# A change to a kernel

A Trainium2 kernel in raw Bass. Each change is traced through the code before it is run; then its result is given, and at the end why.

## The inputs

From the reference program:

~~~python
kernel_name = 'mk_seq_postln_d2_jaxref_r8_6058c7'
~~~

The reference program's inputs, by name, type and shape:

~~~text
L0_attn_resid: float32 [2, 2048, 128]
L0_attn_norm_w: float32 [128]
L0_attn_skip_w: float32 [256, 128]
L0_attn_in_w: float32 [256, 128]
L0_attn_conv_w: float32 [256, 1, 4]
L0_attn_conv_b: float32 [256]
L0_attn_Wd1: float32 [64, 256]
L0_attn_Wd2_w: float32 [256, 64]
L0_attn_Wd2_b: float32 [256]
L0_attn_WB: float32 [16, 256]
L0_attn_WC: float32 [16, 256]
L0_attn_A_log: float32 [256, 16]
L0_attn_W_D: float32 [256]
L0_attn_out_w: float32 [128, 256]
L0_ffn_weight: float32 [128, 128]
L0_ffn_bias: float32 [128]
L0_ffn_delta_w: float32 [128, 4]
L0_ffn_delta_act: float32 [1]
L1_attn_ln_gamma: float32 [128]
L1_attn_ln_beta: float32 [128]
L1_attn_Wq: float32 [128, 1024]
L1_attn_Wk: float32 [128, 1024]
L1_attn_Wv: float32 [128, 1024]
L1_attn_Wo: float32 [1024, 128]
L1_ffn_router_w: float32 [128, 8]
L1_ffn_router_b: float32 [8]
L1_ffn_sw1: float32 [128, 256]
L1_ffn_sb1: float32 [256]
L1_ffn_sw2: float32 [256, 128]
L1_ffn_sb2: float32 [128]
L1_ffn_rw1: float32 [8, 128, 256]
L1_ffn_rb1: float32 [8, 256]
L1_ffn_rw2: float32 [8, 256, 128]
L1_ffn_rb2: float32 [8, 128]
~~~

## The kernel

This version passes the check below. Parts that the changes do not touch are left out, as marked.

~~~python
from contextlib import ExitStack
import numpy as np
import concourse.bass as bass
from concourse import mybir
F32 = mybir.dt.float32
F32R = mybir.dt.float32r
BF16 = mybir.dt.bfloat16
U32 = mybir.dt.uint32
ALU = mybir.AluOpType
ACT = mybir.ActivationFunctionType
X_AXIS = mybir.AxisListType.X
P = 128
BANK = 512
BATCH, SEQ, D = 2, 2048, 128
TILES = SEQ // P
CHUNKS = SEQ // BANK
TPC = BANK // P
E, N, DDELTA, TAPS = 256, 16, 64, 4
EH = E // P
# ... lines 20 to 25 stand in the diff
PAIRS = HEADS // 2
EXPERTS, HID = 8, 256
HH = HID // P
EPS = 1e-5
EXP_LN = "natural_log_exp_and_others"
LN2 = float(np.log(2.0))
ROUND = float(1.5 * 2 ** 23)
def spread(ap, *dims):
    out = ap
    for _ in dims:
        out = out.unsqueeze(len(out.shape))
    return out.to_broadcast(list(ap.shape) + list(dims))
def sem_range(sems):
    return range(min(s.num for s in sems), max(s.num for s in sems) + 1)
class Phase:
    def __init__(self, nc):
        self.nc, self.ctx, self.sems = nc, ExitStack(), []
    def __enter__(self):
        self.ctx.__enter__()
        return self
    def __exit__(self, *a):
        return self.ctx.__exit__(*a)
    def sbuf(self, name, shape, dt=F32):
        return self.ctx.enter_context(self.nc.sbuf_tensor(name, shape, dt))
    def sem(self, name):
        s = self.ctx.enter_context(self.nc.semaphore(name))
        self.sems.append(s)
        return s
class Steps:
    def __init__(self, engine, sem):
        self.engine, self.sem, self.n = engine, sem, 0
    def mark(self, ins):
        self.n += 1
        ins.then_inc(self.sem, 1)
    def wait(self):
        self.engine.wait_ge(self.sem, self.n)
    def link(self, ins):
        self.mark(ins)
        self.wait()
def layer_norm_dve(nc, dve, st, x, tiles, tmp, stat, centred, squared, var_ready, rstd_rough, turn):
    mean, ss, y, t = (stat[:, i, 0:tiles] for i in range(4))
    st.link(nc.vector.reduce_sum(mean, x, X_AXIS))
    st.link(nc.vector.tensor_scalar(mean, mean, 1.0 / D, None, ALU.mult))
    nc.vector.tensor_tensor(x, x, spread(mean, D), ALU.subtract).then_inc(centred, 1)
    dve.wait_ge(squared, turn)
    st.link(nc.vector.reduce_sum(ss, tmp, X_AXIS))
    nc.vector.tensor_scalar(ss, ss, 1.0 / D, EPS, ALU.mult, ALU.add).then_inc(var_ready, 1)
    dve.wait_ge(rstd_rough, turn)
    newton(nc, st, y, ss, t)
    st.link(nc.vector.tensor_tensor(x, x, spread(y, D), ALU.mult))
def newton(nc, st, y, v, t):
    st.link(nc.vector.tensor_tensor(t, y, y, ALU.mult))
    st.link(nc.vector.tensor_tensor(t, t, v, ALU.mult))
    st.link(nc.vector.tensor_scalar(t, t, -0.5, 1.5, ALU.mult, ALU.add))
    st.link(nc.vector.tensor_tensor(y, y, t, ALU.mult))
def layer_norm_act(nc, act, st, x, tiles, tmp, stat, centred, squared, var_ready, rstd_rough, turn):
    ss, y = stat[:, 1, 0:tiles], stat[:, 2, 0:tiles]
    act.wait_ge(centred, turn)
    nc.scalar.activation(tmp, x, ACT.Square).then_inc(squared, 1)
    act.wait_ge(var_ready, turn)
    st.link(nc.scalar.activation(y, ss, ACT.Ln))
    nc.scalar.activation(y, y, ACT.Exp, scale=-0.5).then_inc(rstd_rough, 1)
def fp4_quantise(nc, st, x, blocks, amax, pow2, scale, gain, xs, pw, q, width=QBLOCK):
    st.link(nc.vector.tensor_reduce(amax, x, X_AXIS, ALU.max, apply_absolute_value=True))
    st.link(nc.vector.tensor_scalar(pow2, amax, 1e-30, None, ALU.max))
    st.link(nc.vector.tensor_scalar(pow2.bitcast(U32), pow2.bitcast(U32), 0x7F800000, None, ALU.bitwise_and))
    st.link(nc.vector.tensor_scalar(amax, amax, 0.0, None, ALU.is_equal))
    st.link(nc.vector.scalar_tensor_tensor(pow2, pow2, 0.25, amax, ALU.mult, ALU.add))
    st.link(nc.vector.tensor_tensor(scale, pow2, gain, ALU.mult))
    st.link(nc.vector.reciprocal(amax, scale))
    st.link(nc.vector.tensor_tensor(xs, x, spread(amax, width), ALU.mult))
    st.link(nc.vector.tensor_scalar(xs, xs, 6.0, -6.0, ALU.min, ALU.max))
    st.link(nc.vector.tensor_scalar(pw.bitcast(U32), xs.bitcast(U32), 0x7F800000, None, ALU.bitwise_and))
    st.link(nc.vector.tensor_scalar(pw, pw, 1.0, 4.0, ALU.max, ALU.min))
    st.link(nc.vector.scalar_tensor_tensor(xs, pw, 0.5 * ROUND, xs, ALU.mult, ALU.add))
    st.link(nc.vector.scalar_tensor_tensor(q, pw, -0.5 * ROUND, xs, ALU.mult, ALU.add))
def build(nc, ins, out):
    x_mid = [nc.dram_tensor(f"x_mid_{i}", (BATCH, SEQ, D), F32, kind="Internal").ap() for i in range(2)]
    with Phase(nc) as ph:
        ident = ph.sbuf("ident", [P, P])
        ident_bf = ph.sbuf("ident_bf", [P, P], BF16)
        ones = ph.sbuf("ones", [P, P])
        psum = ph.ctx.enter_context(nc.psum_tensor("psum", [P, 8 * BANK], F32))
# ... lines 109 to 130 left out
def phase1(nc, ins, x_out, ident, ident_bf, ones, psum):
    with Phase(nc) as ph:
# ... lines 133 to 142 left out
        w_d = ph.sbuf("w_d", [P, EH])
        decay = ph.sbuf("decay", [P, EH, N])
        pick = ph.sbuf("pick", [64, 2 * N, P], F32R)
# ... lines 146 to 156 left out
        with Phase(nc) as su, nc.Block() as block:
            pick_f = su.sbuf("pick_f", [64, 2 * N, P])
# ... lines 159 to 161 left out
            loads = [
# ... lines 163 to 168 left out
                (w_d[:], ins["W_D"]),
# ... lines 170 to 175 left out
            ] + [(bcd_wT[:, :, (2 * r + j) * N:(2 * r + j + 1) * N], ins[w].rearrange("(h p) n -> p h n", p=P))
                 for r in range(2) for j, w in enumerate(("WBT", "WCT"))]
            @block.sync
            def _(sp):
                for dst, src in loads:
                    sp.dma_start(dst, src).then_inc(weights, 16)
                sp.wait_ge(weights, 16 * len(loads))
            @block.gpsimd
            def _(pool):
                nc.gpsimd.memset(pick_f[:], 0.0).then_inc(memset, 1)
                pool.wait_ge(memset, 1)
                for r in range(2):
                    nc.gpsimd.affine_select(out=pick_f[:], in_=pick_f[:], compare_op=ALU.not_equal, fill=1.0,
                                            base=-2 * N * r, pattern=[[-1, 2 * N], [0, P]],
# ... lines 190 to 200 left out
            def _(dve):
                st = Steps(dve, step)
                dve.wait_ge(picked, 2)
                st.link(nc.vector.tensor_copy(pick[:], pick_f[:]))
                dve.wait_ge(act_done, 5)
                st.link(nc.vector.tensor_scalar(decay[:], decay[:], -1.0, None, ALU.mult))
                for k in range(TAPS):
                    st.link(nc.vector.tensor_tensor(tap_wT[:, k, :], in_wT[:], conv_rows[:, k, :], ALU.mult))
# ... lines 209 to 212 left out
                st.link(nc.vector.tensor_scalar(wq_small[:, 2, :], wq_small[:, 2, :], gain_act[:, 0:1], None, ALU.mult))
                nc.vector.tensor_tensor(view[0], blocks, spread(wq_small[:, 2, :], QBLOCK),
                                        ALU.mult).then_inc(w_quantised, 1)
# ... lines 216 to 230 left out
        xcT = ph.sbuf("xcT", [P, EH, SEQ])
        gate = ph.sbuf("gate", [P, EH, SEQ])
        delta = ph.sbuf("delta", [P, EH, SEQ])
        dx = ph.sbuf("dx", [P, EH, SEQ])
        bc = ph.sbuf("bc", [64, SEQ], F32R)
        carry = ph.sbuf("carry", [P, N, EH])
# ... lines 237 to 240 left out
def mixer_inputs(nc, ph, ins, b, m):
    resid, work, xnT, xcT, gate, delta, dx, bc = (m[k] for k in "resid work xnT xcT gate delta dx bc".split())
    tap_wT, skip_wT, bcd_wT, d2_wT = (m[k] for k in "tap_wT skip_wT bcd_wT d2_wT".split())
    conv_b, d2_b, norm_w, stat, psum, ident = (m[k] for k in "conv_b d2_b norm_w stat psum ident".split())
    with Phase(nc) as su, nc.Block() as block:
# ... lines 246 to 257 left out
        def _(dve):
# ... lines 259 to 262 left out
            st.link(nc.vector.tensor_tensor(work[:], resid[:], resid[:], ALU.mult))
            st.link(nc.vector.reduce_sum(ss, work[:], X_AXIS))
            nc.vector.tensor_scalar(ss, ss, 1.0 / D, EPS, ALU.mult, ALU.add).then_inc(var_ready, 1)
            dve.wait_ge(rstd_rough, 1)
            newton(nc, st, y, ss, t)
            nc.vector.tensor_tensor(work[:], resid[:], spread(y, D), ALU.mult).then_inc(normed, 1)
            for c in range(CHUNKS):
                dve.wait_ge(turned, c + 1)
                nc.vector.tensor_scalar(xnT[:, TAPS - 1 + c * BANK:TAPS - 1 + (c + 1) * BANK], banks(psum, c),
                                        norm_w[:, 0:1], None, ALU.mult).then_inc(xn_ready, 1)
            for c in range(CHUNKS):
                cols = slice(c * BANK, (c + 1) * BANK)
                dve.wait_ge(bcd_psum, c + 1)
                st.link(nc.vector.tensor_copy(bc[:, cols], banks(psum, 4 + c, parts=64)))
                nc.vector.tensor_tensor(bc[32:64, cols], psum[32:64, (4 + c) * BANK:(5 + c) * BANK],
                                        bc[32:64, cols].bitcast(F32), ALU.subtract).then_inc(bc_done, 1)
            for h in range(EH):
                for c in range(CHUNKS):
                    i = h * CHUNKS + c
                    dve.wait_ge(d2_psum, i + 1)
                    nc.vector.tensor_scalar(delta[:, h, c * BANK:(c + 1) * BANK], banks(psum, i % 4), d2_b[:, h:h + 1],
                                            0.0, ALU.add, ALU.max).then_inc(pos_done, 1)
            dve.wait_ge(soft, 1)
            dve.wait_ge(pos_done, EH * CHUNKS)
            st.link(nc.vector.tensor_tensor(delta[:], delta[:], big[:], ALU.add))
            st.link(nc.vector.tensor_tensor(dx[:], delta[:], xcT[:], ALU.mult))
        @block.scalar
        def _(act):
# ... lines 291 to 293 left out
            st.link(nc.scalar.activation(y, ss, ACT.Ln))
            nc.scalar.activation(y, y, ACT.Exp, scale=-0.5).then_inc(rstd_rough, 1)
            for dst, ready, done in ((xcT, conv_psum, conv_done), (gate, skip_psum, skip_done)):
                for h in range(EH):
                    for c in range(CHUNKS):
                        i = h * CHUNKS + c
                        act.wait_ge(ready, i + 1)
                        bias = conv_b[:, h:h + 1] if dst is xcT else 0.0
                        nc.scalar.activation(dst[:, h, c * BANK:(c + 1) * BANK], banks(psum, 4 * (dst is gate) + i % 4),
                                             ACT.Silu, bias=bias).then_inc(done, 1)
            for c in range(CHUNKS):
                act.wait_ge(bcd_psum, c + 1)
                nc.scalar.copy(delta_hid[64:P, c * BANK:(c + 1) * BANK],
                               psum[64:P, (4 + c) * BANK:(5 + c) * BANK]).then_inc(hid_done, 1)
            for h in range(EH):
                for c in range(CHUNKS):
                    i = h * CHUNKS + c
                    act.wait_ge(pos_done, i + 1)
                    nc.scalar.activation(big[:, h, c * BANK:(c + 1) * BANK], banks(psum, i % 4), ACT.Abs,
                                         bias=d2_b[:, h:h + 1]).then_inc(abs_done, 1)
            act.wait_ge(abs_done, EH * CHUNKS)
            st.link(nc.scalar.activation(big[:], big[:], ACT.Exp, scale=-1.0))
            nc.scalar.activation(big[:], big[:], ACT.Ln, bias=1.0).then_inc(soft, 1)
        @block.tensor
        def _(pe):
            pe.wait_ge(normed, 1)
            for c in range(CHUNKS):
                for j in range(TPC):
                    last = nc.tensor.transpose(psum[:, c * BANK + j * P:c * BANK + (j + 1) * P], work[:, c * TPC + j, :], ident[:])
                last.then_inc(turned, 1)
            pe.wait_ge(xn_ready, CHUNKS + 1)
            for h in range(EH):
                for c in range(CHUNKS):
                    i = h * CHUNKS + c
                    if i >= 4:
                        pe.wait_ge(conv_done, i - 3)
                    for k in range(TAPS):
                        last = nc.tensor.matmul(banks(psum, i % 4), tap_wT[:, k, h * P:(h + 1) * P],
                                                xnT[:, c * BANK + k:c * BANK + k + BANK], start=(k == 0), stop=(k == TAPS - 1))
                    last.then_inc(conv_psum, 1)
            for h in range(EH):
                for c in range(CHUNKS):
                    i = h * CHUNKS + c
                    if i >= 4:
                        pe.wait_ge(skip_done, i - 3)
                    nc.tensor.matmul(banks(psum, 4 + i % 4), skip_wT[:, h * P:(h + 1) * P],
                                     xnT[:, TAPS - 1 + c * BANK:TAPS - 1 + (c + 1) * BANK],
                                     start=True, stop=True).then_inc(skip_psum, 1)
            for c in range(CHUNKS):
                pe.wait_ge(conv_done, EH * CHUNKS)
                pe.wait_ge(skip_done, EH * CHUNKS)
                for h in range(EH):
                    last = nc.tensor.matmul(banks(psum, 4 + c), bcd_wT[:, h, :], xcT[:, h, c * BANK:(c + 1) * BANK],
                                            start=(h == 0), stop=(h == EH - 1))
                last.then_inc(bcd_psum, 1)
            for h in range(EH):
                for c in range(CHUNKS):
                    i = h * CHUNKS + c
                    pe.wait_ge(hid_done, c + 1)
                    if i >= 4:
                        pe.wait_ge(abs_done, i - 3)
                    nc.tensor.matmul(banks(psum, i % 4), d2_wT[64:P, h * P:(h + 1) * P],
                                     delta_hid[64:P, c * BANK:(c + 1) * BANK],
                                     start=True, stop=True).then_inc(d2_psum, 1)
    nc.all_engine_barrier(sems_to_clear=sem_range(su.sems))
def mixer_scan(nc, m):
    xcT, gate, delta, dx, bc, carry, decay, w_d, pick, psum, ident = (
        m[k] for k in "xcT gate delta dx bc carry decay w_d pick psum ident".split())
    b_rep = psum[:, 0:SCAN]
    c_rep = psum[:, SCAN:2 * SCAN]
    y_sum = psum[:, 2 * SCAN:4 * SCAN].rearrange("p (h s) -> p h s", h=EH)
    with Phase(nc) as su:
        c_sb = su.sbuf("c_sb", [P, SLOTS, SCAN])
        a_bar = su.sbuf("a_bar", [P, SLOTS, EH, SCAN])
        fed = su.sbuf("fed", [P, SLOTS, EH, SCAN])
        state = su.sbuf("state", [P, SLOTS, EH, SCAN])
        seen = su.sbuf("seen", [P, SLOTS, EH, SCAN])
        b_psum, c_psum, c_copied, a_ready, fed_ready, scanned, carried, seen_ready, summed, y_read, step = (
            su.sem(s) for s in "b_psum c_psum c_copied a_ready fed_ready scanned carried seen_ready summed y_read step".split())
        items = [(s, n) for s in range(SCANS) for n in range(N)]
# ... lines 374 to 389 stand in the diff
                    if n == 0 and s:
                        pe.wait_ge(y_read, s)
                    for h in range(EH):
                        for k in range(SCAN // BANK):
                            last = nc.tensor.matmul(y_sum[:, h, k * BANK:(k + 1) * BANK], ident[:],
# ... lines 395 to 405 stand in the diff
                    cols = slice(s * SCAN, (s + 1) * SCAN)
                    if i >= SLOTS:
                        act.wait_ge(scanned, i - SLOTS + 1)
                    for h in range(EH):
                        nc.scalar.activation(a_bar[:, i % SLOTS, h, :], delta[:, h, cols], ACT.Exp,
                                             scale=decay[:, h, n:n + 1]).then_inc(a_ready, 1)
                    act.wait_ge(c_psum, i + 1)
                    if i >= SLOTS:
                        act.wait_ge(seen_ready, i - SLOTS + 1)
                    nc.scalar.copy(c_sb[:, i % SLOTS, :], c_rep).then_inc(c_copied, 1)
            @block.vector
            def _(dve):
                st = Steps(dve, step)
                def feed(i):
                    s, n = items[i]
                    dve.wait_ge(b_psum, i + 1)
                    nc.vector.tensor_tensor(fed[:, i % SLOTS], dx[:, :, s * SCAN:(s + 1) * SCAN],
                                            b_rep.unsqueeze(1).to_broadcast([P, EH, SCAN]), ALU.mult).then_inc(fed_ready, 1)
                feed(0)
                for i, (s, n) in enumerate(items):
                    if i + 1 < len(items):
                        if i + 1 >= SLOTS:
                            dve.wait_ge(scanned, i + 2 - SLOTS)
                        feed(i + 1)
                    dve.wait_ge(a_ready, EH * (i + 1))
                    dve.wait_ge(fed_ready, i + 1)
                    if i >= SLOTS:
                        dve.wait_ge(seen_ready, i - SLOTS + 1)
                        dve.wait_ge(carried, i - SLOTS + 1)
                    if s:
                        dve.wait_ge(carried, i - N + 1)
                    for h in range(EH):
                        last = nc.vector.tensor_tensor_scan(state[:, i % SLOTS, h, :], a_bar[:, i % SLOTS, h, :],
                                                            fed[:, i % SLOTS, h, :],
                                                            carry[:, n, h:h + 1] if s else 0.0, ALU.mult, ALU.add)
                        if h < EH - 1:
                            st.mark(last)
                    last.then_inc(scanned, 1)
                    dve.wait_ge(scanned, i + 1)
                    st.wait()
                    nc.vector.tensor_copy(carry[:, n, :].unsqueeze(2), state[:, i % SLOTS, :, SCAN - 1:SCAN]).then_inc(carried, 1)
                    if n == N - 1:
                        cols = slice(s * SCAN, (s + 1) * SCAN)
                        dve.wait_ge(summed, i + 1)
                        for h in range(EH):
                            st.link(nc.vector.scalar_tensor_tensor(dx[:, h, cols], xcT[:, h, cols], w_d[:, h:h + 1],
                                                                   y_sum[:, h, :], ALU.mult, ALU.add))
                        st.link(nc.vector.tensor_tensor(dx[:, :, cols], dx[:, :, cols], gate[:, :, cols], ALU.mult))
                        nc.vector.nop().then_inc(y_read, 1)
            @block.gpsimd
            def _(pool):
                for i, (s, n) in enumerate(items):
                    pool.wait_ge(scanned, i + 1)
                    pool.wait_ge(c_copied, i + 1)
                    if i >= SLOTS:
                        pool.wait_ge(summed, i - SLOTS + 1)
                    nc.gpsimd.tensor_tensor(seen[:, i % SLOTS], state[:, i % SLOTS],
                                            c_sb[:, i % SLOTS, :].unsqueeze(1).to_broadcast([P, EH, SCAN]),
                                            ALU.mult).then_inc(seen_ready, 1)
        nc.all_engine_barrier(sems_to_clear=sem_range(su.sems))
def mixer_output(nc, x_out, b, m):
    resid, work, dx, out_wT, stat, gain_act, ffn_parts, ffn_bias, psum, ident_bf = (
        m[k] for k in "resid work dx out_wT stat gain_act ffn_parts ffn_bias psum ident_bf".split())
    with Phase(nc) as su:
        pw = su.sbuf("pw", [P, TILES, D])
        q = su.sbuf("q", [P, TILES, D])
        qx = su.sbuf("qx", [P, TILES, D], BF16)
        qxT = su.sbuf("qxT", [P, SEQ], BF16)
        small = su.sbuf("small", [P, 3, TILES * NQ])
        projected, step, act_step, centred, squared, var_ready, rstd_rough = (
            su.sem(s) for s in "projected step act_step centred squared var_ready rstd_rough".split())
        quantised, turned, turned_sb, multiplied, stored = (su.sem(s) for s in "quantised turned turned_sb multiplied stored".split())
        norm = (centred, squared, var_ready, rstd_rough)
        with nc.Block() as block:
            @block.tensor
            def _(pe):
                for t in range(TILES):
                    for h in range(EH):
                        last = nc.tensor.matmul(psum[:, t * P:(t + 1) * P], dx[:, h, t * P:(t + 1) * P], out_wT[:, h, :],
                                                start=(h == 0), stop=(h == EH - 1))
                    last.then_inc(projected, 1)
                pe.wait_ge(quantised, 1)
                for c in range(CHUNKS):
                    turn = psum[:, (4 + c) * BANK:(4 + c) * BANK + BANK // 2].bitcast(BF16)
                    for j in range(TPC):
                        last = nc.tensor.transpose(turn[:, j * P:(j + 1) * P], qx[:, c * TPC + j, :], ident_bf[:])
                    last.then_inc(turned, 1)
                for t in range(TILES):
                    pe.wait_ge(turned_sb, t // TPC + 1)
                    for k in range(3):
                        last = nc.tensor.matmul(psum[:, t * P:(t + 1) * P], qxT[:, t * P:(t + 1) * P], ffn_parts[:, k, :],
                                                start=(k == 0), stop=(k == 2))
                    last.then_inc(multiplied, 1)
            @block.vector
            def _(dve):
                st = Steps(dve, step)
                flat = lambda ap: ap.rearrange("p t d -> p (t d)")
                for c in range(CHUNKS):
                    dve.wait_ge(projected, TPC * (c + 1))
                    cols = slice(c * BANK, (c + 1) * BANK)
                    st.link(nc.vector.scalar_tensor_tensor(flat(resid[:])[:, cols], flat(resid[:])[:, cols], 2.0,
                                                           banks(psum, c), ALU.mult, ALU.add))
                layer_norm_dve(nc, dve, st, resid[:], TILES, work[:], stat, *norm, 1)
                cut = lambda ap: ap.rearrange("p t (g w) -> p (t g) w", w=QBLOCK)
                fp4_quantise(nc, st, cut(resid[:]), TILES * NQ, small[:, 0, :], small[:, 1, :], small[:, 2, :],
                             gain_act[:, 0:1].to_broadcast([P, TILES * NQ]), cut(work[:]), cut(pw[:]), cut(q[:]))
                nc.vector.tensor_tensor(cut(qx[:]), cut(q[:]), spread(small[:, 1, :], QBLOCK),
                                        ALU.mult).then_inc(quantised, 1)
                st.link(nc.vector.tensor_tensor(resid[:], resid[:], ffn_bias[:].unsqueeze(1).to_broadcast([P, TILES, D]), ALU.add))
                for c in range(CHUNKS):
                    dve.wait_ge(turned, c + 1)
                    nc.vector.tensor_copy(qxT[:, c * BANK:(c + 1) * BANK],
                                          psum[:, (4 + c) * BANK:(4 + c) * BANK + BANK // 2].bitcast(BF16)).then_inc(turned_sb, 1)
                for c in range(CHUNKS):
                    dve.wait_ge(multiplied, TPC * (c + 1))
                    cols = slice(c * BANK, (c + 1) * BANK)
                    st.link(nc.vector.tensor_tensor(flat(resid[:])[:, cols], flat(resid[:])[:, cols], banks(psum, c), ALU.add))
                layer_norm_dve(nc, dve, st, resid[:], TILES, work[:], stat, *norm, 2)
            @block.scalar
            def _(act):
                st = Steps(act, act_step)
                for turn in (1, 2):
                    layer_norm_act(nc, act, st, resid[:], TILES, work[:], stat, *norm, turn)
        with nc.Block() as block:
            @block.sync
            def _(sp):
                for c in range(CHUNKS):
                    sp.dma_start(tokens(x_out, b, c), resid[:, c * TPC:(c + 1) * TPC, :]).then_inc(stored, 16)
                sp.wait_ge(stored, 16 * CHUNKS)
        nc.all_engine_barrier(sems_to_clear=sem_range(su.sems))
def phase2(nc, ins, x_in, x_out, ident, ident_bf, ones, psum):
    with Phase(nc) as ph:
# ... lines 538 to 549 left out
        common = {k: x for k, x in locals().items() if k not in ("nc", "x_in", "x_out", "ins", "ph")}
        with Phase(nc) as su:
            zero_one = su.sbuf("zero_one", [P, BANK])
            loaded, filled, step = (su.sem(s) for s in ("loaded", "filled", "step"))
            with nc.Block() as block:
# ... lines 555 to 560 left out
                def _(dve):
                    st = Steps(dve, step)
                    st.link(nc.vector.memset(zero_one[:], 0.0))
                    spots = [(s, h, slice(c * BANK, (c + 1) * BANK)) for s in range(2) for h in range(2) for c in range(CHUNKS)]
                    for s, h, cols in spots:
                        spare = slice(64 * (1 - h), 64 * (1 - h) + 64)
                        nc.vector.tensor_copy(k_main[spare, s, h, cols], zero_one[spare, :]).then_inc(filled, 1)
                        nc.vector.tensor_copy(q_main[spare, s, h, cols], zero_one[spare, :]).then_inc(filled, 1)
                    dve.wait_ge(filled, 2 * len(spots))
                    st.link(nc.vector.memset(zero_one[:], 1.0))
                    for s, h, cols in spots:
                        at = 64 * (1 - h)
                        nc.vector.tensor_copy(k_main[at:at + 2, s, h, cols], zero_one[at:at + 2, :]).then_inc(filled, 1)
# ... lines 574 to 581 left out
def attention_input(nc, x_in, b, m):
    xaT, attnT, stat, gamma, beta, psum, ident = (m[k] for k in "xaT attnT stat gamma beta psum ident".split())
    with Phase(nc) as su:
# ... lines 585 to 589 left out
        with nc.Block() as block:
# ... lines 591 to 595 left out
            def _(dve):
# ... lines 597 to 600 left out
                nc.vector.nop().then_inc(normed, 1)
                for c in range(CHUNKS):
                    dve.wait_ge(turned, c + 1)
                    nc.vector.tensor_scalar(xaT[:, c * BANK:(c + 1) * BANK], banks(psum, c), gamma[:, 0:1], beta[:, 0:1],
                                            ALU.mult, ALU.add).then_inc(turned_sb, 1)
# ... lines 606 to 632 left out
def hi(h):
    return slice(64 * h, 64 * h + 64)
def lo(h):
    return slice(64 * (1 - h), 64 * (1 - h) + 64)
def piece(c):
    return slice(c * BANK, (c + 1) * BANK)
# ... lines 639 to 642 left out
def make_shift(nc, st, quarters, maxima, shift):
    st.link(nc.vector.reduce_max(maxima, quarters.rearrange("p (n k) -> p n k", k=CHUNKS), X_AXIS))
    st.link(nc.vector.tensor_scalar(maxima, maxima, -1.0, None, ALU.mult))
    st.link(nc.vector.tensor_copy(shift[:, :, 0], maxima))
    return nc.vector.tensor_tensor(shift[:, :, 1], maxima, shift[:, :, 0], ALU.subtract)
def turn_shift(nc, dst, shift, ident_bf):
    for h in range(2):
        at = 64 * (1 - h)
        for j in range(TPC):
            last = nc.tensor.matmul(dst[at:at + 2, j * P:(j + 1) * P], shift[:, h * TPC + j, :], ident_bf[:],
                                    start=True, stop=True)
    return last
def project(nc, dst, w, xaT, i):
    c = i % CHUNKS
    if i < 2 * CHUNKS:
        return nc.tensor.matmul(dst, w[:, 1 - i // CHUNKS, :], xaT[:, piece(c)], start=True, stop=True)
    for j in range(TPC):
        last = nc.tensor.matmul(dst[:, j * P:(j + 1) * P], xaT[:, (c * TPC + j) * P:(c * TPC + j + 1) * P], w[:, 2, :],
# ... lines 661 to 669 left out
def rest_parts(nc, done, src, main, cross, i):
    c = piece(i % CHUNKS)
    for h in range(2):
        at = lo(h) if i < CHUNKS else hi(h)
        last = nc.vector.tensor_tensor(cross[at, h, c], src[hi(h), :], main[hi(h), h, c].bitcast(F32), ALU.subtract)
        if h == 0:
            last.then_inc(done, 1)
    return last
def attention_first(nc, ins, m):
    xaT, w_qkv, w_o, v, k_main, k_cross, q_main, q_cross, ident_bf, psum = (
        m[k] for k in "xaT w_qkv w_o v k_main k_cross q_main q_cross ident_bf psum".split())
    with Phase(nc) as su:
# ... lines 682 to 690 left out
        with nc.Block() as block:
# ... lines 692 to 718 left out
            def _(act):
# ... lines 720 to 728 left out
                for h in range(2):
                    at = 64 * (1 - h)
                    nc.scalar.copy(qm[at:at + 2, h, piece(0)], shift_bank[at:at + 2, :]).then_inc(shift_read, 1)
# ... lines 732 to 748 left out
def attention_pairs(nc, ins, couple, m):
# ... lines 750 to 754 left out
    for u, (g, kt) in enumerate(units):
        what = BANK7_AT.get(kt)
        if what in ("den", "out") and g:
            uses.append((what, g - 1, u))
        elif what is not None and what not in ("den", "out"):
            uses.append((what, g, u))
    uses += [("den", GC - 1, len(units)), ("out", GC - 1, len(units))]
    at_unit = {u: k for k, (what, g, u) in enumerate(uses) if u < len(units)}
    use_of = {(what, g): k for k, (what, g, u) in enumerate(uses)}
    with Phase(nc) as su:
# ... lines 765 to 785 left out
        with nc.Block() as block:
# ... lines 787 to 801 left out
            def _(pe):
# ... lines 803 to 807 left out
                def scores(u):
# ... lines 809 to 816 left out
                    for h in range(2):
                        dst = s_bank(u)[:, piece(h)]
                        cols = piece(g % CHUNKS)
                        nc.tensor.matmul(dst, km[:, h, kt * P:(kt + 1) * P], qm[:, h, cols], start=True, stop=False)
                        last = nc.tensor.matmul(dst, kc[:, h, kt * P:(kt + 1) * P], qc[:, h, cols], start=False, stop=True)
# ... lines 822 to 832 left out
                def use_bank7(k):
                    what, g, _ = uses[k]
                    if k:
                        pe.wait_ge(bank7_free, k)
                    if what == "den":
# ... lines 838 to 840 left out
                    elif what == "out":
                        pe.wait_ge(o_ready, g + 1)
                        last = nc.tensor.matmul(bank7, w_o[:, g // CHUNKS, :], o_raw[:], start=True, stop=True)
                    elif what == "shift":
                        pe.wait_ge(shift_ready, g + 1)
                        last = turn_shift(nc, bank7, shift, ident_bf)
                    else:
                        w, = buffers(g + CHUNKS, w_qkv)
                        if g % CHUNKS == 0 and what == 0:
                            pe.wait_ge(weights, 64 * (g // CHUNKS + 1))
                        last = project(nc, bank7, w, xaT, 3 * (g % CHUNKS) + what)
# ... lines 852 to 866 left out
            def _(act):
                nc.scalar.preload_act_table_set(EXP_LN)
                def read_bank7(k):
                    what, g, _ = uses[k]
                    if what == "out":
                        return
                    act.wait_ge(bank7_full, k + 1)
                    if what == "den":
# ... lines 875 to 877 left out
                    elif what == "shift":
                        qm, = buffers(g + 1, q_main)
                        for h in range(2):
                            at = 64 * (1 - h)
                            last = nc.scalar.copy(qm[at:at + 2, h, piece((g + 1) % CHUNKS)], bank7[at:at + 2, :])
                            last.then_inc(shift_read, 1)
                        act.wait_ge(shift_read, 2 * (g + 1))
                        nc.scalar.nop().then_inc(bank7_free, 1)
                    else:
                        i = 3 * (g % CHUNKS) + what
# ... lines 888 to 916 left out
            def _(pool):
                n = 0
                for u, (g, kt) in enumerate(units):
# ... lines 920 to 924 left out
                    if kt == BY_GPSIMD[0]:
                        if g >= 2:
                            pool.wait_ge(den_ready, g - 1)
                        nc.gpsimd.tensor_scalar(sums, src, 1.0, 1.0, ALU.mult, ALU.mult).then_inc(added_g, 1)
                    else:
                        pool.wait_ge(added_g, n)
                        nc.gpsimd.tensor_tensor(sums, sums, src, ALU.add).then_inc(added_g, 1)
                    n += 1
            @block.vector
            def _(dve):
                st = Steps(dve, step)
                def read_bank7(k):
                    what, g, _ = uses[k]
                    if what == "den":
                        dve.wait_ge(rec_rough, g + 1)
                        nc.vector.tensor_tensor(newt[:], rec[:], bank7, ALU.mult).then_inc(bank7_free, 1)
                        dve.wait_ge(bank7_free, k + 1)
                        st.link(nc.vector.scalar_tensor_tensor(rec[:], newt[:], -2.0, rec[:], ALU.add, ALU.mult))
                        dve.wait_ge(o_copied, g + 1)
                        nc.vector.scalar_tensor_tensor(o_raw[:], o_raw[:], -1.0, rec[:], ALU.mult, ALU.mult).then_inc(o_ready, 1)
                    elif what == "out":
                        dve.wait_ge(bank7_full, k + 1)
                        cols = piece(g % CHUNKS)
                        nc.vector.tensor_tensor(attnT[:, cols], attnT[:, cols], bank7, ALU.add).then_inc(bank7_free, 1)
                    elif what != "shift" and 3 * (g % CHUNKS) + what < 2 * CHUNKS:
                        i = 3 * (g % CHUNKS) + what
# ... lines 951 to 954 left out
                for u, (g, kt) in enumerate(units):
# ... lines 956 to 958 left out
                    if kt == 0 and g:
                        dve.wait_ge(added_v, added)
                        dve.wait_ge(added_g, g * len(BY_GPSIMD))
                        nc.vector.tensor_tensor(den_v[:], den_v[:], den_g[:, (g - 1) % 2], ALU.add).then_inc(den_ready, 1)
# ... lines 963 to 967 left out
                    if kt in BY_VECTOR:
# ... lines 969 to 973 left out
                        else:
                            dve.wait_ge(added_v, added)
                            nc.vector.tensor_tensor(den_v[:], den_v[:], p[:, u % LIVE], ALU.add).then_inc(added_v, 1)
# ... lines 977 to 981 left out
                nc.vector.tensor_tensor(den_v[:], den_v[:], den_g[:, (GC - 1) % 2], ALU.add).then_inc(den_ready, 1)
# ... lines 983 to 986 left out
def attention_output(nc, x_in, x_out, b, m):
    attnT, stat, psum, ident = (m[k] for k in "attnT stat psum ident".split())
    with Phase(nc) as su:
# ... lines 990 to 995 left out
        with nc.Block() as block:
# ... lines 997 to 1008 left out
            def _(dve):
# ... lines 1010 to 1012 left out
                for c in range(CHUNKS):
                    dve.wait_ge(turned, c + 1)
                    cols = slice(c * BANK, (c + 1) * BANK)
                    st.link(nc.vector.tensor_tensor(flat[:, cols], flat[:, cols], banks(psum, c), ALU.add))
# ... lines 1017 to 1028 left out
def phase3(nc, ins, x_in, out, ident, ident_bf, ones, psum):
# ... lines 1030 to 1033 left out
    with Phase(nc) as ph:
# ... lines 1035 to 1042 left out
        with Phase(nc) as su:
# ... lines 1044 to 1055 left out
            with nc.Block() as block:
                @block.sync
                def _(sp):
                    for dst, src in loads:
                        sp.dma_start(dst, src).then_inc(loaded, 16)
# ... lines 1061 to 1082 left out
        with nc.Fori(0, groups) as g, Phase(nc) as su:
            (loaded, step, act_step, turned, turned_sb, logits, biased, exped, weighted, w_turned, w_turned_sb,
             up_psum, hid_ready, down_psum, down_read, scaled, summed, centred, squared, var_ready, rstd_rough, stored) = (
                su.sem(s) for s in (
                    "loaded step act_step turned turned_sb logits biased exped weighted w_turned w_turned_sb up_psum "
                    "hid_ready down_psum down_read scaled summed centred squared var_ready rstd_rough stored").split())
# ... lines 1089 to 1092 left out
            with nc.Block() as block:
# ... lines 1094 to 1097 left out
                def _(pe):
# ... lines 1099 to 1114 left out
                    def down(e):
# ... lines 1116 to 1120 left out
                        for j in range(TPC):
                            dst = down_bank(e)[:, j * P:(j + 1) * P]
                            if e == ALL - 1:
                                nc.tensor.matmul(dst, weightT[:, j * P:(j + 1) * P], down_b[:], start=True, stop=False)
                            for k in range(HH):
                                last = nc.tensor.matmul(dst, hid[:, e % 2, k, j * P:(j + 1) * P], down_w[:, e, k, :],
# ... lines 1127 to 1156 left out
                def _(dve):
# ... lines 1158 to 1161 left out
                    st.link(nc.vector.tensor_tensor(probs[:], small_bank[:, 0:TPC * EXPERTS].rearrange("p (t e) -> p t e", e=EXPERTS),
                                                    router_b[:].unsqueeze(1).to_broadcast([P, TPC, EXPERTS]), ALU.add))
# ... lines 1164 to 1168 left out
                    st.link(nc.vector.tensor_tensor(probs[:], probs[:], wide(col[:, 0, :]), ALU.mult))
# ... lines 1170 to 1172 left out
                    for k in range(2):
                        st.link(nc.vector.reduce_max(col[:, 0, :], left[:], X_AXIS))
                        st.link(nc.vector.tensor_tensor(mask[:], left[:], wide(col[:, 0, :]), ALU.is_equal))
                        st.link(nc.vector.tensor_tensor(mask[:], mask[:], ordered, ALU.mult))
                        st.link(nc.vector.tensor_reduce(col[:, 1, :], mask[:], X_AXIS, ALU.min))
                        st.link(nc.vector.tensor_tensor(mask[:], ordered, wide(col[:, 1, :]), ALU.is_equal))
                        st.link(nc.vector.scalar_tensor_tensor(left[:], mask[:], -2.0, left[:], ALU.mult, ALU.add))
                    st.link(nc.vector.tensor_scalar(mask[:], left[:], 0.0, None, ALU.is_lt))
                    nc.vector.tensor_tensor(w, mask[:], probs[:], ALU.mult).then_inc(weighted, 1)
                    dve.wait_ge(weighted, 1)
                    for e in range(ALL):
                        dve.wait_ge(down_psum, e + 1)
                        src = down_bank(e).rearrange("p (t d) -> p t d", d=D)
                        if e < ALL - 1:
                            if e >= 2:
                                dve.wait_ge(summed, e - 1)
                            nc.vector.tensor_tensor(part[:, e % 2], src, spread(weight[:, :, e], D), ALU.mult).then_inc(down_read, 1)
                        else:
                            dve.wait_ge(summed, EXPERTS)
                            st.link(nc.vector.tensor_tensor(mixed[:], mixed[:], src, ALU.add))
                    layer_norm_dve(nc, dve, st, mixed[:], TPC, work[:], stat, *norm, 1)
                @block.gpsimd
                def _(pool):
                    pool.wait_ge(loaded, 16)
                    for e in range(EXPERTS):
                        pool.wait_ge(down_read, e + 1)
                        if e:
                            pool.wait_ge(summed, e)
                        nc.gpsimd.tensor_tensor(mixed[:], x[:] if e == 0 else mixed[:], part[:, e % 2], ALU.add).then_inc(summed, 1)
# ... lines 1202 to 1207 left out
def lay_out(**inputs):
    def c(a):
        return np.ascontiguousarray(a)
    i = {k: np.asarray(v) for k, v in inputs.items()}
# ... lines 1212 to 1227 left out
def kernel(**inputs):
# ... lines 1229 to 1231 left out
    arrays = {f"in_{name}": a for name, a in lay_out(**inputs).items()}
    ins = {name[3:]: nc.dram_tensor(name, a.shape, mybir.dt.from_np(a.dtype), kind="ExternalInput").ap()
           for name, a in arrays.items()}
# ... lines 1235 to 1237 left out
~~~

## The check

Each version is built for the chip and then run in the instruction-level simulator with its race detector on. The run must end, and the outputs must be finite and agree with the reference within bounds. A version can fail by a data race, a semaphore race, a deadlock, NaN or inf, wrong values, a read of memory that it has not written, or a refusal by the build. The simulator fills memory that was never written with NaN and refuses most reads of bytes that still belong to an earlier tile.

## Change 1, to the kernel above

~~~diff
--- before.py
+++ after.py
@@ -20,6 +20,7 @@
 SCAN = 1024
 SCANS = SEQ // SCAN
 SLOTS = 2
+LEAD = 3
 QBLOCK = 32
 NQ = D // QBLOCK
 HEADS, DH = 16, 64
@@ -374,16 +375,18 @@
         with nc.Block() as block:
             @block.tensor
             def _(pe):
-                def replicate(i):
+                def replicate(i, what):
+                    if i >= len(items):
+                        return
                     s, n = items[i]
-                    for what, dst, done, free in ((0, b_rep, b_psum, fed_ready), (1, c_rep, c_psum, c_copied)):
-                        if i >= 1:
-                            pe.wait_ge(free, i)
-                        for k in range(SCAN // BANK):
-                            at = s * SCAN + k * BANK
-                            last = nc.tensor.matmul(dst[:, k * BANK:(k + 1) * BANK], pick[:, what * N + n, :],
-                                                    bc[:, at:at + BANK], start=True, stop=True)
-                        last.then_inc(done, 1)
+                    dst, done, free = ((b_rep, b_psum, fed_ready), (c_rep, c_psum, c_copied))[what]
+                    if i >= 1:
+                        pe.wait_ge(free, i)
+                    for k in range(SCAN // BANK):
+                        at = s * SCAN + k * BANK
+                        last = nc.tensor.matmul(dst[:, k * BANK:(k + 1) * BANK], pick[:, what * N + n, :],
+                                                bc[:, at:at + BANK], start=True, stop=True)
+                    last.then_inc(done, 1)
                 def sum_states(i):
                     s, n = items[i]
                     pe.wait_ge(seen_ready, i + 1)
@@ -395,11 +398,13 @@
                                                     seen[:, i % SLOTS, h, k * BANK:(k + 1) * BANK],
                                                     start=(n == 0), stop=(n == N - 1))
                     last.then_inc(summed, 1)
-                replicate(0)
+                for i in range(LEAD):
+                    replicate(i, 0)
+                    replicate(i, 1)
                 for i in range(len(items)):
-                    if i + 1 < len(items):
-                        replicate(i + 1)
+                    replicate(i + LEAD, 0)
                     sum_states(i)
+                    replicate(i + LEAD, 1)
             @block.scalar
             def _(act):
                 for i, (s, n) in enumerate(items):
~~~

### Trace

1. The diff, hunk by hunk.
 - Constants: `LEAD = 3` is added beside `SLOTS = 2`.
 - `replicate(i)` becomes `replicate(i, what)`. It returns early when `i >= len(items)`, and one call handles either B (`b_rep`, `b_psum`, `fed_ready`) or C (`c_rep`, `c_psum`, `c_copied`). `b_rep` is `psum[:, 0:1024]` (banks 0-1) and `c_rep` is banks 2-3.
 - PE main loop: the prologue becomes B and C for items 0, 1, 2. The body becomes `replicate(i + LEAD, 0)`, `sum_states(i)`, `replicate(i + LEAD, 1)`. No tile or semaphore is added.

2. Sizes. `SCANS = 2048 // 1024 = 2` and `N = 16`, so `items` has 32 entries: 0-15 with s=0, and 16-31 with s=1. Item 15 has `n == N - 1` and item 16 has `n == 0`. `y_sum` is `psum[:, 2048:4096]`, banks 4-7, untouched by the replicated rows.

3. New names and operands. Is anything unbound or illegal? `LEAD` is at module level. The tuple indexed by `[what]` gives the same destination and semaphores as the old loop did. The matmul still writes 512 fp32 columns, which is one bank, with `start=True, stop=True`. For `i + LEAD >= 32` the guard returns before `items[i]` is read, so there is no index error. Each B and C item is still issued once, in index order: 0, 1, 2 in the prologue and 3..31 in the loop. `b_psum` and `c_psum` each end at 32. Legal.

4. Overwrite of `b_rep`. Can item i's rows land while item i-1's are being read? The call does `pe.wait_ge(free, i)` with `free = fed_ready`, and `feed(j)` raises `fed_ready` to j+1 on completion. `fed_ready >= i` therefore means `feed(i - 1)` has finished reading. For C, `c_copied >= i` means the ACT copy of item i-1 has finished. A lead of three in the code does not mean three items resident in PSUM: there is still one B buffer and one C buffer, each guarded. No race here.

5. Prologue by hand.
 - B0 and C0 go without a wait. `feed(0)` waits `b_psum >= 1` and gives `fed_ready = 1`.
 - B1 waits `fed_ready >= 1` and runs; C1 waits `c_copied >= 1`, set by ACT item 0, which needs nothing but C0.
 - DVE iteration 0 calls `feed(1)` (the test `i + 1 >= SLOTS` is 1 >= 2, false), so `fed_ready = 2`. B2 passes.
 - C2 waits `c_copied >= 2`: ACT item 1 has no slot wait, since 1 < `SLOTS`. Passes.
 The prologue finishes.

6. First trip, i=0. `replicate(3, 0)` waits `fed_ready >= 3`, which is `feed(2)`. DVE calls `feed(2)` in iteration 1, after `scanned >= 1`. Iteration 0's scan needs `a_ready >= 2` and `fed_ready >= 1`, both available, and no sum. So DVE reaches iteration 1, `b_psum >= 3` holds from B2, and `fed_ready` becomes 3. B3 runs. `sum_states(0)` waits `seen_ready >= 1`; Pool needs `scanned >= 1` and `c_copied >= 1`. Passes. C3 waits `c_copied >= 3`: ACT item 2 waits `scanned >= 1`, `c_psum >= 3`, `seen_ready >= 1`. Passes.

7. Middle trip, i=7. `replicate(10, 0)` waits `fed_ready >= 10`, which is `feed(9)`, called in DVE iteration 8. DVE must therefore finish iteration 7 before PE issues `sum_states(7)`. Does iteration 7 or the front of 8 depend on sum 7? Iteration 7's scan needs `seen_ready >= 6` and `carried >= 6`; Pool's seen item 5 needs `summed >= 4`, which sums 0-3 gave long before. `feed(9)` needs `scanned >= 8` and `b_psum >= 10`; B9 was issued in trip 6. No dependency on sum 7, so this trip passes.

8. The general relation: PE in trip i demands that DVE has entered iteration i+1 before `sum_states(i)` is issued. Is there an iteration whose tail waits for its own sum? Yes: under `if n == N - 1`, DVE does `dve.wait_ge(summed, i + 1)`. The first such iteration is i=15.

9. Trip i=15 by hand. At its start PE has completed sums 0-14 at most, so `summed` can reach 15.
 - PE: `replicate(18, 0)` executes `pe.wait_ge(free, 18)`, that is, `fed_ready >= 18`. This comes before `sum_states(15)` in PE's instruction stream.
 - `fed_ready` reaches 18 only when `feed(17)` completes. DVE calls `feed(17)` as `feed(i + 1)` with i=16.
 - DVE iteration 15: `feed(16)` waits `scanned >= 15` and `b_psum >= 17`; B16 was issued in trip 13. `fed_ready` becomes 17. The scan and carry copy run, then `n == 15` makes DVE wait `summed >= 16`.
 - `summed` reaches 16 only from `sum_states(15)`, which PE has not reached.

10. Can anything reorder its way out? `fed_ready` has one producer, the DVE `feed`, and `summed` one producer, `last.then_inc(summed, 1)` in `sum_states`. The Trainium skill says each engine has its own instruction stream and that on PE only weight loads are pulled ahead, with matmuls kept in program order. The PE wait stands before the matmuls of sum 15, and the DVE wait stands before iteration 16. DVE holds `fed_ready` at 17, PE holds `summed` at 15. The cycle is closed on every schedule.

11. Was the cycle present before? The old trip 15 ran `replicate(16)` ahead of `sum_states(15)`, needing `fed_ready >= 16`, or `feed(15)`, issued in DVE iteration 14. That precedes the wait on `summed >= 16`, so the old order was free. With a distance of 2 the need would be `feed(16)`, at the head of iteration 15, still ahead of the wait. Distance 3 is the first to cross the chunk boundary.

12. Remaining places. Could C stall earlier? `replicate(i + 3, 1)` waits for `c_copied >= i + 3`, ACT item i+2, which needs `seen_ready >= i + 1` and `scanned >= i + 1`. The preceding `sum_states(i)` has already waited on `seen_ready >= i + 1`. No stall. `seen` slots are still protected by Pool's `summed >= i - SLOTS + 1`. No wait gains a second incrementer.

13. Weighing. Buffer guards, bounds and operand legality hold, and trips 0-14 advance with correct data. At trip 15 of the first `mixer_scan`, PE waits for `fed_ready >= 18` while DVE waits for `summed >= 16`, each behind the other. This is certain and is met before any output is written, so the forecast is a deadlock.

Verdict before the run: it deadlocks (chance of passing: 2 in 100).

### Result

The version deadlocked.

~~~text
DeadlockException: Deadlock detected!
simulate(): machine quiescent with 38 timeline(s) still parked — deadlock:
  core 0 I-1252: parked on SemWait { wait: SyncWait { sync_type: semaphore, id: 136, ant_name: Some("summed"), wait_mode: sem_ge_imm, wait_value: Some(16), wait_reg: None }, receive_overhead_ns: 7 }
  core 0 I-1538: parked on SemWait { wait: SyncWait { sync_type: semaphore, id: 133, ant_name: Some("scanned"), wait_mode: sem_ge_imm, wait_value: Some(17), wait_reg: None }, receive_overhead_ns: 8 }
  core 0 I-1611: parked on SemWait { wait: SyncWait { sync_type: semaphore, id: 97, ant_name: Some("barrier_Pool_Activation_PE_DVE_SP_release"), wait_mode: sem_ge_imm, wait_value: Some(1), wait_reg: None }, receive_overhead_ns: 0 }
  core 0 I-701: parked on SemWait { wait: SyncWait { sync_type: semaphore, id: 132, ant_name: Some("fed_ready"), wait_mode: sem_ge_imm, wait_value: Some(18), wait_reg: None }, receive_overhead_ns: 29 }
[cut]
~~~

## Trying a fix

Step 9 found it: in the cut message, I-701 is PE at `fed_ready` 18 and I-1252 is DVE at `summed` 16. A repair must issue `sum_states(15)` before B18's wait. Reordering only trips with `n == N - 1` keeps `LEAD = 3`; lowering it would shorten every lead.

~~~diff
--- before.py
+++ after.py
@@ -403,6 +403,10 @@
                     replicate(i, 1)
                 for i in range(len(items)):
-                    replicate(i + LEAD, 0)
+                    closes = items[i][1] == N - 1
+                    if not closes:
+                        replicate(i + LEAD, 0)
                     sum_states(i)
+                    if closes:
+                        replicate(i + LEAD, 0)
                     replicate(i + LEAD, 1)
             @block.scalar
~~~

Sum 15 now needs only `seen_ready >= 16`, so `summed` reaches 16, DVE passes its tail, and `feed(17)` releases B18; B17 was issued in trip 14. Trip 14 needs `feed(16)`, which precedes the DVE wait, and sum 16 finds `y_read` at 1. Trip 31 issues no replication. Each guard keeps its count and B and C keep their index order, so a hidden second fault is the small remaining risk. Chance of passing: 95 in 100.

The patched version passed the check.

The run confirms that the reordered trip 15 ends the deadlock; the patched version was not run on a chip. It cures the fault and gives up one overlap: B18 no longer goes ahead of `sum_states(15)`. Not every repair "must issue `sum_states(15)` before B18's wait": on the DVE side, moving the tail's `summed` wait behind `feed(17)` would also break the cycle.

## Why change 1 failed

The deciding rule comes from the code: an engine must not wait for a buffer release that lies beyond another engine's wait on its own later work. Before the change, B16 in trip 15 waited for `feed(15)`, issued in DVE iteration 14, ahead of the tail that waits for `summed >= 16`.

A chip would hang too (not run): the wait is cyclic, and the Trainium skill on debugging hangs names unsatisfiable semaphore waits as a cause.

The trace in hindsight. The forecast was right, and step 9 decided it. Step 11 holds in finding distance 3 to be the first that crosses the boundary; that distance 2 would have passed was not run. Step 12's finding, that the C side does not stall first, agrees with the parked `fed_ready` wait. The patched version keeps distance 3 and passes with the order changed only where `n == N - 1`, which bears out steps 8 and 9. No second fault showed.

To carry over. When a producer engine's lead over its consumer is lengthened, take each place where another engine waits on the producer's own later work, and check that the buffer release now demanded does not lie beyond that wait.
